# A change to a kernel

A Trainium2 kernel in raw Bass. Each change is traced through the code before it is run; then its result is given, and at the end why.

## The inputs

The reference program's inputs, by name, type and shape:

~~~text
L0_attn_a_x: float32 [8, 512, 256]
L0_attn_a_w_qkv: float32 [256, 768]
L0_attn_a_w_out: float32 [256, 256]
L0_attn_a_pos_bias: float32 [44, 16]
L0_attn_a_scale_embed: float32 [44, 16]
L0_attn_a_if_gain: float32 [16]
L0_attn_b_Wq: float32 [256, 256]
L0_attn_b_bq: float32 [256]
L0_attn_b_Wk: float32 [256, 256]
L0_attn_b_bk: float32 [256]
L0_attn_b_Wv: float32 [256, 256]
L0_attn_b_bv: float32 [256]
L0_attn_b_Wo: float32 [256, 256]
L0_attn_b_bo: float32 [256]
L0_ffn_enc_W: float32 [256, 512]
L0_ffn_enc_b: float32 [512]
L0_ffn_s2c_W: float32 [512, 64]
L0_ffn_s2c_b: float32 [64]
L0_ffn_rW1: float32 [64, 64]
L0_ffn_rb1: float32 [64]
L0_ffn_rW2: float32 [64, 8]
L0_ffn_rb2: float32 [8]
L0_ffn_We1: float32 [8, 64, 256]
L0_ffn_be1: float32 [8, 256]
L0_ffn_We2: float32 [8, 256, 64]
L0_ffn_be2: float32 [8, 64]
L0_ffn_c2s_W: float32 [64, 512]
L0_ffn_c2s_b: float32 [512]
L0_ffn_dec_W: float32 [512, 256]
L0_ffn_dec_b: float32 [256]
L0_ffn_ln_g: float32 [256]
L0_ffn_ln_b: float32 [256]
~~~

## The kernel

This version passes the check below. Parts that the changes do not touch are left out, as marked.

~~~python
import concourse.bass as bass
from concourse import mybir
from concourse.alu_op_type import AluOpType as ALU
from contextlib import ExitStack
from collections import namedtuple
import numpy as np
P = 128
NB, T, D = 8, 512, 256
TT = T // P
KD = D // P
H, HD = 16, 16
HS = 32
HPT = P // HD
NEAR = 41
SLOTS = [NEAR - 1 - s for s in range(NEAR)] + [96, 128, 384]
REF_OF = [NEAR - 1 - s for s in range(NEAR)] + [42, 41, 43]
J = len(SLOTS)
GROUP_J = [16, 16, 12]
NG = len(GROUP_J)
PAD = 384
BW = P + NEAR - 1
FF, M, E, EH = 512, 64, 8, 256
KF = FF // P
NEG = -1.0e30
EPS = 1e-5
PACK_A = [("ident", P), ("pos_bias", 2 * NG), ("w_qkv", KD * 3 * D), ("w_out_a", KD * D), ("gain", KD)]
PACK_B = [
# ... lines 28 to 32 left out
PACK_S = [("pair_sel", (E // 2) * P), ("slot_mask", 4 * HS), ("se", J), ("is_slot", NG * P), ("ahead", T), ("causal", P),
          ("causal_T", P), ("we1", E * EH)]
def columns(names):
    at, n = {}, 0
    for name, w in names:
        at[name] = (n, n + w)
        n += w
    return at, n
AT, KEPT_W = columns(PACK_A + PACK_B)
AT_S, SETUP_W = columns(PACK_S)
A_W = sum(w for _, w in PACK_A)
S_W = SETUP_W - E * EH
Call = namedtuple("Call", "stage i a b f batch")
IN_PAIR = {"A": 2, "B": 2, "F": 4}
SHARED = {"A": "AB", "B": "AB", "F": "F"}
NORM_PHASES = ["stats", "pow", "xn", "turn"]
TILES = [
# ... lines 50 to 54 left out
OUTPUTS = [("on", 0), ("on", 1), ("oNT", 0), ("pr", 0), ("on", 2), ("oNT", 1), ("pr", 1), ("on", 3), ("oNT", 2),
           ("pr", 2), ("oNT", 3), ("pr", 3)]
EXPERTS = [
# ... lines 58 to 61 left out
PHASES = {
# ... lines 63 to 68 left out
WEIGHTS = {
# ... lines 70 to 86 left out
SPAN = {"A": (0, 1), "B": (0, 1), "F": (0.056, 0.916)}
def merged(stages):
    order = []
    for s in stages:
        weights = WEIGHTS["F beside " + stages[0] if s == "F" else s]
        total, done = sum(weights), 0
        for name, w in zip(PHASES[s], weights, strict=True):
            done += w
            first, span = SPAN[s]
            order.append((first + span * done / total, s, name))
    return [(s, name) for _, s, name in sorted(order, key=lambda x: x[0])]
def together(**programs):
    ahead = {s: next(p, None) for s, p in programs.items()}
    for s, name in merged(list(programs)):
        if ahead[s] == name:
            ahead[s] = next(programs[s], None)
    assert not any(ahead.values()), ahead
BANKS = {"A": ([0, 1, 2, 3], [4]), "B": ([0, 1, 2, 3], [4]), "F": ([5, 6, 7], [])}
SHARE = [[(0,), (1,), (2,), (3,)], [(0,), (1,), (2,), (3,)], [(0, 1), (2, 3)], [(0, 1, 2, 3)]]
QUADS = H // 4
STEPS = [(g, k) for g in range(QUADS) for k in range(TT)]
MAX_FILLS = [[(3, 0)], [(2, 0), (0, 3 * P)], [(1, 0)]]
def plan():
    order = {"A": [("xnT", 0), ("xnT", 1)], "B": [("xnT", 0), ("xnT", 1)], "F": [("xnT", 0), ("xnT", 1)]}
    qkv = [("qk", m) for m in range(4)] + [("v", n) for n in range(2)]
    a = order["A"]
    a.extend(qkv + [("sT", g) for g in range(2 * NG)])
    for kind, i in TILES:
        if kind == "tS":
            a.extend([("tS", i, 0), ("tS", i, 1)])
        elif kind == "keys":
            a.extend([("pA", i, q) for q in range(4)] + [("pB", i, q) for q in range(2) if i > 0])
        elif kind != "p":
            a.append((kind, i))
    b = order["B"]
    b.extend(qkv)
    for h in range(H):
        b.extend([("S", h, n) for n in range(len(MAX_FILLS))])
        if h == HPT + 1:
            b.append(("mT", 0))
    b.append(("mT", 1))
    for n in range(len(STEPS) + 1):
        if n < len(STEPS):
            b.extend([("ST", *STEPS[n], m) for m in range(len(SHARE[STEPS[n][1]]))])
        if n > 0 and STEPS[n - 1][1] == 0:
            b.append(("oT", STEPS[n - 1][0]))
    b.extend(OUTPUTS)
    f = order["F"]
    f.extend([("enc", m) for m in range(KF)] + ["cont", "rh", "lg"] + EXPERTS)
    f.extend([("c2s", m) for m in range(KF)] + [("dec", n) for n in range(TT // 2)])
    fills, uses = {}, {}
    for s, names in order.items():
        turn, used, fills[s] = [0, 0], [0] * 8, {}
        for name in names:
            held = int(name[0] == "oT")
            bank = BANKS[s][held][turn[held] % len(BANKS[s][held])]
            turn[held] += 1
            fills[s][name] = (bank, used[bank])
            used[bank] += 1
        uses[s] = used
    return fills, uses
FILLS, USES = plan()
PRODUCTS = [(hf, g, col, r) for hf in range(2) for g in range(NG) for r in range(4) for col in range(GROUP_J[g] // 4)]
FIRST = [hf * J + 16 * g for hf in range(2) for g in range(NG)]
LAST = [n - 1 for n in FIRST[1:]] + [2 * J - 1]
def slot(n):
    _, g, col, r = PRODUCTS[n]
    return 16 * g + 4 * col + r
ATTN_SETUP = 11
DVE_SETUP = 25
PARITY = ("_even", "_odd")
NORM = {"var": 1, "rstd": 1, "xn_ready": TT}
SIGNALS = {
    "A": {
        **NORM, "x_loaded": 16, "vs_shifted": 64, "prod_made": 2 * J,
        "prod_used": 2 * J - len(LAST), "pa_ready": TT,
        "band_written_even": 16 * TT // 2, "band_written_odd": 16 * TT // 2,
        "band_read_even": 16 * TT // 2, "band_read_odd": 16 * TT // 2, "far_ready": TT, "oN_ready": TT,
        "dve_step": 22, "pool_step": 8,
    },
    "B": {
        **NORM, "hi_ready": 4, "r1_ready": 4, "mid_ready": 4, "lo_ready": 4,
        "split_written": 16 * 3, "stack_read": 16 * 13, "maxima_ready": 2,
        "maxima_written_even": 16, "maxima_written_odd": 16, "maxima_read_even": 16, "maxima_read_odd": 16,
        "pv_done": 12, "dve_step": 16,
    },
    "F": {
        **NORM, "var_2": 1, "rstd_2": 1, "lgd_ready": 1, "gexp_ready": 1, "gates_ready": 1, "dect_ready": TT,
        "moe_ready": 1, "cont_lo_ready": 1, "x_ready": 1, "dve_step": 21,
    },
}
def build(nc, x_dram, kept_dram, setup_dram, out_dram):
    fp32, bf16, fp32r = mybir.dt.float32, mybir.dt.bfloat16, mybir.dt.float32r
    ACT = mybir.ActivationFunctionType
    AX = mybir.AxisListType.X
    band_dram = nc.dram_tensor("band", (TT, P * (BW + 1) * H), fp32, kind="Internal").ap()
    maxima_dram = nc.dram_tensor("maxima", (2, 3, HPT, T), bf16, kind="Internal").ap()
    split_dram = nc.dram_tensor("splits", (3, 4 * P, T), bf16, kind="Internal").ap()
    ctx = ExitStack()
    with ctx:
        def sb(name, shape, dt=fp32):
            return ctx.enter_context(nc.sbuf_tensor(name, shape, dt))
        kept = sb("kept", [P, KEPT_W])
        x_in = sb("x_in", [P, TT, D])
# ... lines 191 to 198 left out
        V = sb("V", [P, TT, H, HS])
# ... lines 200 to 204 left out
        q_bias = sb("q_bias", [P, KD])
# ... lines 206 to 216 left out
        ARENA = {"AB": 15300, "F": 8890}
        arena = {k: sb("arena_" + k, [P, n]) for k, n in ARENA.items()}
        taken = {}
        def part(n, of="AB", at=None):
            a = taken.get(of, 0) if at is None else at
            taken[of] = a + n
            assert taken[of] <= ARENA[of], taken[of]
            return arena[of][:, a:a + n]
# ... lines 225 to 228 left out
        RD = 9
# ... lines 230 to 236 left out
        v_near = part((TT - 1) * H * HS).rearrange("p (i h d) -> p i h d", i=TT - 1, h=H)
        far = part(2 * D).rearrange("p (r h d) -> p r h d", r=2, h=H)
        far_t = part(D).rearrange("p (h d) -> p h d", h=H)
        mx = part(TT * H).rearrange("p (i h) -> p i h", i=TT)
        far_den = part(2 * H).rearrange("p (r h) -> p r h", r=2)
        qk32 = part(4 * T, at=0).rearrange("p (m t) -> p m t", m=4)
        split = part(4 * 3 * T // 2).bitcast(bf16).rearrange("p (m s t) -> p m s t", m=4, s=3)
        RS = 2
        p_T = part(RS * 4 * T, at=0).rearrange("p (r c q) -> p r c q", r=RS, c=4)
        oT_all = part(QUADS * T).rearrange("p (g t) -> p g t", g=QUADS)
        q_st = part(H * T // 2).bitcast(bf16).rearrange("p (h t) -> p h t", h=H)
        k_st = part(H * T // 2).bitcast(bf16).rearrange("p (h t) -> p h t", h=H)
        neg_max = part(TT * H).rearrange("p (h i) -> p h i", h=H)
# ... lines 250 to 254 left out
        RH = 8
# ... lines 256 to 281 left out
        def c(name, a=0, n=None):
            lo, hi = AT[name]
            return kept[:, lo + a:hi if n is None else lo + a + n]
        def c3(name, k):
            return c(name).rearrange("p (k n) -> p k n", k=k)
        def s_only(name):
            lo, hi = AT_S[name]
            return setup_only[:, lo:hi]
        ident = c("ident")
        w_qkv, w_out = c3("w_qkv", KD), c3("w_out_a", KD)
        wq, wk, wv, wo = (c3(n, KD) for n in ("wq", "wk", "wv", "wo"))
        enc_w, s2c_w, dec_w = c3("enc_w", KD), c3("s2c_w", KF), c3("dec_w", KF)
        we2 = c("we2").rearrange("p (e k m) -> p e k m", e=E, k=2)
        bank = [ctx.enter_context(nc.psum_tensor(f"bank{i}", [P, T], fp32)) for i in range(8)]
        full = [ctx.enter_context(nc.semaphore(f"bank{i}_full")) for i in range(8)]
        free = [ctx.enter_context(nc.semaphore(f"bank{i}_read")) for i in range(8)]
        sem = {s: {n: ctx.enter_context(nc.semaphore(f"{s}_{n}")) for n in names} for s, names in SIGNALS.items()}
        y_stored = [ctx.enter_context(nc.semaphore("y_stored" + x)) for x in PARITY]
        pack_a_loaded, pack_b_loaded, pack_s_loaded, setup_dve, setup_pool, setup_pe, setup_band = (
            ctx.enter_context(nc.semaphore(n)) for n in ("pack_a_loaded", "pack_b_loaded", "pack_s_loaded", "setup_dve",
                                                         "setup_pool", "setup_pe", "setup_band"))
        SETTLED = (pack_a_loaded, 16)
        def calls_before(u, s):
            return IN_PAIR[s], {"A": u.a, "B": u.b, "F": u.f}[s]
        def nth(u, name, k):
            per, (in_pair, ahead_) = SIGNALS[u.stage][name], calls_before(u, u.stage)
            return sem[u.stage][name], u.i * (in_pair * per) + (ahead_ * per + k)
        def fills_before(u, name):
            n, before = FILLS[u.stage][name]
            counts = [(calls_before(u, s), USES[s][n]) for s in SHARED[u.stage]]
            return n, sum(k * w for (k, _), w in counts), before + sum(a * w for (_, a), w in counts)
        def place(u, name, of=free):
            n, _ = FILLS[u.stage][name]
            return bank[n], of[n]
        def bank_full(u, name):
            n, per_pair, before = fills_before(u, name)
            return full[n], u.i * per_pair + (before + 1)
        def bank_read(u, name):
            n, per_pair, before = fills_before(u, name)
            return free[n], u.i * per_pair + (before + 2)
        def bank_free(u, name):
            n, per_pair, before = fills_before(u, name)
            return free[n], u.i * per_pair + (before + 1)
        def latest(u, names):
            fills = FILLS[u.stage]
            last = {fills[name][0]: name for name in sorted(names, key=lambda x: fills[x][1])}
            return list(last.values())
        def covered(u, name, others):
            return [x for x in latest(u, others) if FILLS[u.stage][x][0] != FILLS[u.stage][name][0]]
        def product_used(u, n):
            if n in LAST:
                return bank_full(u, ("sT", LAST.index(n)))
            return nth(u, "prod_used", sum(k not in LAST for k in range(n + 1)))
        def step_done(u, n):
            g, k = STEPS[n]
            return bank_full(u, ("oT", g)) if k == TT - 1 else nth(u, "pv_done", 3 * g + k + 1)
        def rows_of(dram, u):
            b = u.i * 2 + u.batch
            part_ = dram[b:b + 1] if isinstance(u.i, int) else dram[bass.ds(b, 1), :, :]
            return part_.rearrange("o (i p) n -> p (o i) n", p=P)
        PAIRS = NB // 2
        FIRST_A = Call("A", 0, 0, 0, 0, 0)
        def pair(i):
            return [(Call("A", i, 1, 0, 0, 1), Call("F", i, 0, 0, 0, 0)),
                    (Call("B", i, 2, 0, 0, 0), Call("F", i, 0, 0, 1, 1)),
                    (Call("B", i, 2, 1, 0, 1), Call("F", i, 0, 0, 2, 0)),
                    (Call("A", i, 2, 2, 0, 2), Call("F", i, 0, 0, 3, 1))]
        def rounds(engine, local, causal_, experts):
            def one(attn, moe_call):
                if attn.stage == "A":
                    together(A=local(attn), F=experts(moe_call))
                else:
                    together(B=causal_(attn), F=experts(moe_call))
# ... lines 355 to 365 left out
        def _(sp):
            def load_x(u, batch):
                sp.dma_start(x_in[:], rows_of(x_dram, u._replace(batch=batch))).then_inc(sem["A"]["x_loaded"], 16)
# ... lines 369 to 379 left out
            def local_attention(u):
                sp.wait_ge(*SETTLED)
                sp.wait_ge(*bank_read(u, ("v", 1)))
                vs_shifted = sem["A"]["vs_shifted"]
                sp.dma_start(v_96[0:96, 1:TT], V[32:P, 0:TT - 1]).then_inc(vs_shifted, 16)
# ... lines 385 to 388 left out
                for k, written in ((0, True), (1, True), (0, False), (1, False), (2, True), (2, False), (3, True),
                                   (3, False)):
                    sp.wait_ge(*SETTLED)
                    if written:
                        sp.wait_ge(*nth(u, "pa_ready", k + 1))
# ... lines 394 to 401 left out
                if not (isinstance(u.i, int) and 2 * u.i + u.batch == NB - 1):
                    sp.wait_ge(*SETTLED)
                    sp.wait_ge(*bank_read(u, ("pr", TT - 1)))
                    load_x(u, u.batch + 1)
            def causal_attention(u):
                for s in range(3):
                    sp.wait_ge(*SETTLED)
                    sp.wait_ge(*nth(u, ("hi_ready", "mid_ready", "lo_ready")[s], 4))
                    sp.dma_start(split_dram[s].rearrange("(m p) t -> p m t", p=P), split[:, :, s, :]
                                 ).then_inc(sem["B"]["split_written"], 16)
                sp.wait_ge(*SETTLED)
                sp.wait_ge(*nth(u, "split_written", 16 * 3))
                for slot_, parts in enumerate([(0, 0), (0, 1), (1, 0), (1, 1), (0, 2), (2, 0)]):
                    for half, st in enumerate([q_st, k_st]):
                        src = split_dram[parts[half], half * KD * P:(half + 1) * KD * P]
                        sp.dma_start(st[slot_ * HD:(slot_ + 1) * HD, :, :], src.rearrange("(h d) t -> d h t", d=HD)
                                     ).then_inc(sem["B"]["stack_read"], 16)
                sp.dma_start(k_st[6 * HD:6 * HD + 3, :, :].rearrange("p h (n t) -> p (h n) t", t=P),
                             ones_b[0:3, :].unsqueeze(1).broadcast_to([3, H * TT, P])
                             ).then_inc(sem["B"]["stack_read"], 16)
                for hf in range(2):
                    sp.wait_ge(*SETTLED)
                    sp.wait_ge(*bank_read(u, ("mT", hf)))
                    sp.dma_start(maxima_dram[hf].rearrange("s h t -> (s h) t"), max_T[0:3 * HPT, hf, :]
                                 ).then_inc(sem["B"]["maxima_written" + PARITY[hf]], 16)
                    sp.wait_ge(*SETTLED)
                    sp.wait_ge(*nth(u, "maxima_written" + PARITY[hf], 16))
                    sp.dma_start(q_st[6 * HD:6 * HD + 3, hf * HPT:(hf + 1) * HPT, :], maxima_dram[hf]
                                 ).then_inc(sem["B"]["maxima_read" + PARITY[hf]], 16)
            def store_y(u):
                sp.wait_ge(*SETTLED)
                sp.wait_ge(*nth(u, "x_ready", 1))
                sp.dma_start(rows_of(out_dram, u), x_of[u.batch][:]).then_inc(y_stored[u.batch], 16)
            def one(attn, moe_call):
                (local_attention if attn.stage == "A" else causal_attention)(attn)
                if moe_call.f >= 2:
                    store_y(moe_call)
# ... lines 439 to 450 left out
        def _(pool):
# ... lines 452 to 455 left out
            pool.wait_ge(setup_pool, 4)
            nc.gpsimd.memset(V[:, :, :, HD:HD + 1], 1.0).then_inc(setup_pool, 1)
            pool.wait_ge(setup_pool, 5)
            def power(u, norm, which=""):
                pool.wait_ge(*nth(u, "var" + which, 1))
                nc.gpsimd.tensor_tensor(norm.rstd[:], norm.var[:], minus_half[:], ALU.pow
                                        ).then_inc(sem[u.stage]["rstd" + which], 1)
            def local_attention(u):
                step = [0]
                def link(ins):
                    step[0] += 1
                    ins.then_inc(sem["A"]["pool_step"], 1)
                    pool.wait_ge(*nth(u, "pool_step", step[0]))
# ... lines 469 to 478 left out
                    def p_of(s):
                        return p_nat[:, i % 2, s, :].unsqueeze(2).broadcast_to([P, H, HD])
# ... lines 481 to 494 left out
            def causal_attention(u):
                yield "pow"
                power(u, norms["AB"])
            def experts(u):
                yield "pow"
                power(u, norms["F"])
                yield "pow_2"
                power(u, norms["F"], "_2")
# ... lines 503 to 506 left out
        def _(act):
            act.wait_ge(setup_dve, ATTN_SETUP)
            def read_xnT(u, norm):
                for k in range(KD):
                    act.wait_ge(*bank_full(u, ("xnT", k)))
                    ps, read = place(u, ("xnT", k))
                    nc.scalar.copy(norm.xnT[:, k, :], ps[:]).then_inc(read, 1)
            def read_oNT(u, i):
                act.wait_ge(*bank_full(u, ("oNT", i)))
                ps, read = place(u, ("oNT", i))
                nc.scalar.copy(oNT[:, i % 2, :, :], ps[:, 0:KD * P].rearrange("p (k t) -> p k t", k=KD)
                               ).then_inc(read, 1)
            def local_attention(u):
# ... lines 520 to 532 left out
                for g in range(2 * NG):
# ... lines 534 to 537 left out
                    nc.scalar.activation(sT[0:rows, g, :], ps[0:rows, :], ACT.Identity,
                                         bias=c("pos_bias", g, 1)[0:rows, :]).then_inc(read, 1)
                for kind, i in TILES:
                    if kind not in ("p", "keys", "oT", "oNT"):
                        continue
                    yield (kind, i)
                    if kind == "p":
                        act.wait_ge(*bank_read(u, ("tS", i, 0)))
                        act.wait_ge(*bank_read(u, ("tS", i, 1)))
                        nc.scalar.activation(p_nat[:, i % 2], p_nat[:, i % 2], ACT.Exp
                                             ).then_inc(sem["A"]["pa_ready"], 1)
# ... lines 549 to 554 left out
                    elif kind == "oT":
                        act.wait_ge(*bank_full(u, ("oT", i)))
                        ps, read = place(u, ("oT", i))
                        nc.scalar.copy(oTs[:, i % 2, :], ps[:]).then_inc(read, 1)
                    else:
                        read_oNT(u, i)
            def causal_attention(u):
                yield "turn"
                read_xnT(u, norms["AB"])
                yield "qkv"
                for m in range(4):
                    act.wait_ge(*bank_full(u, ("qk", m)))
                    ps, read = place(u, ("qk", m))
                    if m < KD:
                        nc.scalar.activation(qk32[:, m, :], ps[:], ACT.Identity, bias=q_bias[:, m:m + 1],
                                             scale=HD ** -0.5).then_inc(read, 1)
                    else:
                        nc.scalar.activation(qk32[:, m, :], ps[:], ACT.Identity, bias=c("bk", m - KD, 1)
                                             ).then_inc(read, 1)
                    act.wait_ge(*bank_read(u, ("qk", m)))
                    nc.scalar.copy(split[:, m, 0, :], qk32[:, m, :]).then_inc(sem["B"]["hi_ready"], 1)
                yield "split"
                for m in range(4):
                    act.wait_ge(*nth(u, "r1_ready", m + 1))
                    nc.scalar.copy(split[:, m, 1, :], qk32[:, m, :]).then_inc(sem["B"]["mid_ready"], 1)
                for hf in range(2):
                    yield ("max", HPT // 2) if hf == 0 else "maxT"
                    act.wait_ge(*bank_full(u, ("mT", hf)))
                    ps, read = place(u, ("mT", hf))
                    nc.scalar.copy(max_T[0:3 * HPT, hf, :], ps[0:3 * HPT, 0:T // 2].bitcast(bf16)).then_inc(read, 1)
                for n in range(len(STEPS) + 1):
                    yield ("step", n)
# ... lines 587 to 597 left out
                    if n > 0 and STEPS[n - 1][1] == TT - 1:
                        g = STEPS[n - 1][0]
                        act.wait_ge(*bank_full(u, ("oT", g)))
                        ps, read = place(u, ("oT", g))
                        nc.scalar.copy(oT_all[:, g, :], ps[:]).then_inc(read, 1)
                for i in range(TT):
                    yield ("oNT", i)
# ... lines 605 to 663 left out
        def _(dve):
            setup = [0]
            def once(ins):
                setup[0] += 1
                ins.then_inc(setup_dve, 1)
                dve.wait_ge(setup_dve, setup[0])
# ... lines 670 to 693 left out
            def link(u, ins):
                step[u.stage] += 1
                ins.then_inc(sem[u.stage]["dve_step"], 1)
                dve.wait_ge(*nth(u, "dve_step", step[u.stage]))
            def counted(u):
                assert step[u.stage] == SIGNALS[u.stage]["dve_step"], (u.stage, step)
# ... lines 700 to 716 left out
            def layer_norm(u, src, norm):
                yield from moments(u, src, norm, EPS)
                for i in range(TT):
                    nc.vector.tensor_scalar(norm.xn[:, i, :], src[:, i, :], norm.mv[:, i, 0:1], norm.rstd[:, i:i + 1],
                                            ALU.subtract, ALU.mult).then_inc(sem[u.stage]["xn_ready"], 1)
# ... lines 722 to 738 left out
            def normalise_local(u, i):
                dve.wait_ge(*bank_full(u, ("on", i)))
                ps, read = place(u, ("on", i))
                o = ps[:].rearrange("p (h d) -> p h d", h=H)
                link(u, nc.vector.tensor_tensor(den[:, i % 2, :], o[:, :, HD], far_den[:, i % 2], ALU.add))
                link(u, nc.vector.reciprocal(den[:, i % 2, :], den[:, i % 2, :]))
                dve.wait_ge(*nth(u, "far_ready", i + 1))
                on = oN[:, i % 2, :].rearrange("p (h d) -> p h d", h=H)
                nc.vector.tensor_tensor(on, o[:, :, 0:HD], far[:, i % 2], ALU.add).then_inc(read, 1)
                dve.wait_ge(*bank_read(u, ("on", i)))
                nc.vector.tensor_tensor(on, on, den[:, i % 2, :].unsqueeze(2).broadcast_to([P, H, HD]), ALU.mult
                                        ).then_inc(sem["A"]["oN_ready"], 1)
            def local_attention(u):
                step["A"] = 0
                yield from layer_norm(u, x_in, norms["AB"])
                for n in range(2 * J):
# ... lines 755 to 762 left out
                    nc.vector.tensor_tensor(prod[:, n % RD, :], qT[:, hf, :], kT[:, hf, at:at + T],
                                            ALU.mult).then_inc(sem["A"]["prod_made"], 1)
                for kind, i in TILES:
                    if kind not in ("tS", "keys", "on", "pr"):
# ... lines 767 to 782 left out
                    else:
# ... lines 784 to 787 left out
                        nc.vector.tensor_tensor(x_of[u.batch % 2][:, i, :], ps[:, 0:D], x_in[:, i, :], ALU.add
                                                ).then_inc(read, 1)
                dve.wait_ge(*bank_read(u, ("pr", TT - 1)))
                counted(u)
            def causal_attention(u):
                step["B"] = 0
                x_ = x_of[u.batch]
                yield from layer_norm(u, x_, norms["AB"])
                yield "qkv"
                for n in range(2):
                    dve.wait_ge(*bank_full(u, ("v", n)))
                    ps, read = place(u, ("v", n))
                    for i in range(2):
                        ins = nc.vector.tensor_tensor(
                            V[:, 2 * n + i, :, 0:HD], ps[:, i * D:(i + 1) * D].rearrange("p (h d) -> p h d", h=H),
                            c("bv").rearrange("p (h d) -> p h d", h=H), ALU.add)
                    ins.then_inc(read, 1)
                yield "split"
                for m in range(4):
                    dve.wait_ge(*nth(u, "hi_ready", m + 1))
                    nc.vector.tensor_tensor(qk32[:, m, :], qk32[:, m, :], split[:, m, 0, :], ALU.subtract
                                            ).then_inc(sem["B"]["r1_ready"], 1)
                for m in range(4):
                    dve.wait_ge(*nth(u, "mid_ready", m + 1))
                    nc.vector.tensor_tensor(split[:, m, 2, :], qk32[:, m, :], split[:, m, 1, :], ALU.subtract
                                            ).then_inc(sem["B"]["lo_ready"], 1)
                for h in range(H):
                    if h % 2 == 0:
                        yield ("max", h // 2)
                    for n, tiles in enumerate(MAX_FILLS):
                        dve.wait_ge(*bank_full(u, ("S", h, n)))
                        ps, read = place(u, ("S", h, n))
# ... lines 820 to 823 left out
                    if h % HPT == HPT - 1:
# ... lines 825 to 827 left out
                        for x in latest(u, [("S", h, n) for n in range(len(MAX_FILLS))]):
                            dve.wait_ge(*bank_read(u, x))
                        link(u, nc.vector.tensor_copy(max_parts[:, hf, :, 0, :], nm))
                        link(u, nc.vector.tensor_tensor(rest, nm, max_parts[:, hf, :, 0, :], ALU.subtract))
                        link(u, nc.vector.tensor_copy(max_parts[:, hf, :, 1, :], rest))
                        nc.vector.tensor_tensor(max_parts[:, hf, :, 2, :], rest, max_parts[:, hf, :, 1, :],
                                                ALU.subtract).then_inc(sem["B"]["maxima_ready"], 1)
                for kind, i in OUTPUTS:
                    if kind == "on":
# ... lines 837 to 842 left out
                        nc.vector.tensor_tensor(on, o[:, :, 0:HD], den[:, i % 2, :].unsqueeze(2).broadcast_to([P, H, HD]),
                                                ALU.mult).then_inc(read, 1)
                    elif kind == "pr":
                        yield (kind, i)
                        dve.wait_ge(*bank_full(u, ("pr", i)))
                        ps, read = place(u, ("pr", i))
                        nc.vector.tensor_tensor(x_[:, i, :], ps[:, 0:D], x_[:, i, :], ALU.add).then_inc(read, 1)
                        dve.wait_ge(*bank_read(u, ("pr", i)))
                        link(u, nc.vector.tensor_tensor(x_[:, i, :], x_[:, i, :], c("bo"), ALU.add))
                counted(u)
            def experts(u):
# ... lines 854 to 892 left out
                for p in range(E // 2):
# ... lines 894 to 900 left out
                    if p > 0:
                        dve.wait_ge(*bank_read(u, ("eo", p)))
                        ins = nc.vector.tensor_tensor(moe[:], moe[:], moe_t[:], ALU.add)
                        if p == E // 2 - 1:
# ... lines 905 to 931 left out
                once(nc.vector.memset(t[:], 0.0))
            once(nc.vector.memset(rh[M:M + 1, :], 1.0))
            dve.wait_ge(pack_b_loaded, 32)
            once(nc.vector.tensor_scalar(half_enc_b[:], c("enc_b"), 0.5, None, ALU.mult))
            once(nc.vector.tensor_scalar(half_c2s_b[:], c("c2s_b"), 0.5, None, ALU.mult))
            once(nc.vector.tensor_scalar(q_bias[:], c("bq"), HD ** -0.5, None, ALU.mult))
            once(nc.vector.tensor_scalar(c("s2c_w"), c("s2c_w"), 0.5, None, ALU.mult))
            once(nc.vector.tensor_scalar(c("dec_w"), c("dec_w"), 0.5, None, ALU.mult))
            we1_flat, rounded = we1[:].rearrange("p e n -> p (e n)"), arena["F"][:, SETUP_W:SETUP_W + E * EH]
            once(nc.vector.tensor_copy(rounded.bitcast(fp32r), s_only("we1")))
            once(nc.vector.tensor_copy(we1_flat[0:M, :], s_only("we1")[0:M, :]))
            once(nc.vector.tensor_tensor(we1_flat[M:P, :], s_only("we1")[M:P, :], rounded[M:P, :], ALU.subtract))
            dve.wait_ge(setup_pe, 2)
# ... lines 945 to 949 left out
        def _(pe):
            pe.wait_ge(setup_dve, ATTN_SETUP)
            pe.wait_ge(setup_pool, 5)
            def product(u, name, out, pairs, read=()):
                for x in covered(u, name, read):
                    pe.wait_ge(*bank_read(u, x))
                pe.wait_ge(*bank_free(u, name))
                ps, full_ = place(u, name, full)
                for n, (w, x) in enumerate(pairs):
                    ins = nc.tensor.matmul(out(ps), w, x, start=n == 0, stop=n == len(pairs) - 1)
                ins.then_inc(full_, 1)
            def turn_xn(u, norm):
                pe.wait_ge(*nth(u, "xn_ready", TT))
                for k in range(KD):
                    pe.wait_ge(*bank_free(u, ("xnT", k)))
                    ps, full_ = place(u, ("xnT", k), full)
                    for i in range(TT):
                        ins = nc.tensor.transpose(ps[:, i * P:(i + 1) * P], norm.xn[:, i, k * P:(k + 1) * P], ident)
                    ins.then_inc(full_, 1)
            def xnT_read(u):
                for x in latest(u, [("xnT", k) for k in range(KD)]):
                    pe.wait_ge(*bank_read(u, x))
            def queries_keys_values(u, w_of, v_of):
                xnT_read(u)
# ... lines 974 to 1006 left out
            def turn_scores(u, i):
                for hf in range(2):
                    for x in covered(u, ("tS", i, hf), [("sT", hf * NG + g) for g in range(NG)]):
                        pe.wait_ge(*bank_read(u, x))
                    pe.wait_ge(*bank_free(u, ("tS", i, hf)))
                    ps, full_ = place(u, ("tS", i, hf), full)
                    for g in range(NG):
                        rows = GROUP_J[g] * HPT
                        ins = nc.tensor.transpose(ps[:, g * P:g * P + rows], sT[0:rows, hf * NG + g, i * P:(i + 1) * P],
                                                  ident[0:rows, 0:rows])
                    ins.then_inc(full_, 1)
            def local_attention(u):
# ... lines 1019 to 1037 left out
                for kind, i in TILES:
# ... lines 1039 to 1062 left out
                    elif kind == "oT":
                        for x in covered(u, ("oT", i), [("pA", i, q) for q in range(4)]
                                         + [("pB", i, q) for q in range(2 if i > 0 else 0)]):
                            pe.wait_ge(*bank_read(u, x))
                        pe.wait_ge(*bank_free(u, ("oT", i)))
                        ps, full_ = place(u, ("oT", i), full)
# ... lines 1069 to 1080 left out
            def turn_maxima(u, hf):
                pe.wait_ge(*nth(u, "maxima_ready", hf + 1))
                pe.wait_ge(*bank_free(u, ("mT", hf)))
                ps, full_ = place(u, ("mT", hf), full)
                nc.tensor.matmul(ps[:, 0:P], ident_b[:], causal[:], start=True, stop=True)
                for i in range(TT):
                    ins = nc.tensor.transpose(ps[0:3 * HPT, i * P // 2:(i + 1) * P // 2].bitcast(bf16),
                                              max_parts[:, hf, i, :, :].rearrange("p s h -> p (s h)"), ident_b[:])
                ins.then_inc(full_, 1)
            def causal_attention(u):
# ... lines 1091 to 1093 left out
                queries_keys_values(u, lambda m, k: (wq, wk)[m // KD][:, k, (m % KD) * P:(m % KD + 1) * P],
                                    lambda k: wv[:, k, :])
                K = 6 * HD
                for h in range(H):
                    if h % 2 == 0:
                        yield ("max", h // 2)
                    if h == 0:
                        pe.wait_ge(*nth(u, "stack_read", 16 * 13))
                    for n, tiles in enumerate(MAX_FILLS):
                        pe.wait_ge(*bank_free(u, ("S", h, n)))
                        ps, full_ = place(u, ("S", h, n), full)
                        for i, at in tiles:
                            nc.tensor.matmul(ps[:, at:at + (i + 1) * P], q_st[0:K, h, i * P:(i + 1) * P],
                                             k_st[0:K, h, 0:(i + 1) * P], start=True, stop=False,
# ... lines 1108 to 1115 left out
                for n in range(len(STEPS) + 1):
                    yield ("step", n)
                    if n == 0:
                        for x in latest(u, [("v", 0), ("v", 1)]):
                            pe.wait_ge(*bank_read(u, x))
                    if n < len(STEPS):
                        g, k = STEPS[n]
                        w = T - k * P
                        if k == 0 and g % 2 == 0:
                            pe.wait_ge(*nth(u, "maxima_read" + PARITY[g // 2], 16))
                        for m, cols in enumerate(SHARE[k]):
                            pe.wait_ge(*bank_free(u, ("ST", g, k, m)))
                            ps, full_ = place(u, ("ST", g, k, m), full)
                            for at, col in enumerate(cols):
                                h = 4 * g + col
# ... lines 1131 to 1136 left out
                    if n > 0:
                        g, k = STEPS[n - 1]
                        w = T - k * P
                        for x in latest(u, [("ST", g, k, m) for m in range(len(SHARE[k]))]):
                            pe.wait_ge(*bank_read(u, x))
                        if k == 0:
                            pe.wait_ge(*bank_free(u, ("oT", g)))
                            ps_o, full_o = place(u, ("oT", g), full)
                        for col in range(4):
                            ins = nc.tensor.matmul(ps_o[HS * col:HS * (col + 1), k * P:T], V[:, k, 4 * g + col, :],
                                                   p_T[:, (n - 1) % RS, col, 0:w], start=k == 0, stop=k == TT - 1,
                                                   skip_group_check=True)
                        ins.then_inc(full_o if k == TT - 1 else sem["B"]["pv_done"], 1)
                for kind, i in OUTPUTS:
                    yield (kind, i)
# ... lines 1152 to 1229 left out
            ins.then_inc(setup_pe, 1)
            pe.wait_ge(setup_dve, DVE_SETUP)
            rounds(pe, local_attention, causal_attention, experts)
def lay_out(a):
    def rows(w, k):
        return w.reshape(k, P, -1).transpose(1, 0, 2).reshape(P, -1)
    def padded(w):
        out = np.zeros((P,) + w.shape[1:], np.float32)
        out[:w.shape[0]] = w
        return out.reshape(P, -1)
    def spread(v):
        return np.broadcast_to(v[None, :], (P, v.shape[0]))
    A, B, F = ({k[len(p):]: v for k, v in a.items() if k.startswith(p)} for p in ("L0_attn_a_", "L0_attn_b_", "L0_ffn_"))
# ... lines 1243 to 1248 left out
    bias = np.zeros((P, 2, NG), np.float32)
# ... lines 1250 to 1253 left out
            ahead[16 * g + j, :SLOTS[16 * g + j]] = NEG
            for hf in range(2):
                bias[at, hf, g] = A["pos_bias"][REF_OF[16 * g + j], hf * HPT:(hf + 1) * HPT]
    pair_ = np.zeros((P, E // 2, P), np.float32)
    for e in range(E):
        pair_[[e, E + e, 2 * E + e], e // 2, (e % 2) * M:(e % 2 + 1) * M] = 1.0
    parts = {
        "ident": np.eye(P, dtype=np.float32), "slot_mask": slot_mask, "is_slot": is_slot, "ahead": ahead,
        "pos_bias": bias,
        "se": np.tile(A["scale_embed"][REF_OF].T, (HPT, 1)), "w_qkv": rows(A["w_qkv"], KD),
        "w_out_a": rows(A["w_out"], KD), "gain": np.repeat(A["if_gain"], HD).reshape(KD, P).T,
        "wq": rows(B["Wq"], KD), "wk": rows(B["Wk"], KD), "wv": rows(B["Wv"], KD), "wo": rows(B["Wo"], KD),
        "bq": B["bq"].reshape(KD, P).T, "bk": B["bk"].reshape(KD, P).T, "bv": spread(B["bv"]), "bo": spread(B["bo"]),
        "enc_w": rows(F["enc_W"], KD), "enc_b": F["enc_b"].reshape(KF, P).T, "s2c_w": rows(np.concatenate([F["s2c_W"], F["s2c_W"]], axis=1), KF),
        "s2c_b": np.tile(F["s2c_b"], 2)[:, None], "rw1": padded(F["rW1"]), "rb1": padded(F["rb1"][:, None]),
        "rw2": padded(np.concatenate([F["rW2"], F["rb2"][None]])),
        "we1": np.tile(F["We1"].transpose(1, 0, 2), (2, 1, 1)), "be1": F["be1"].reshape(2 * E, P).T,
        "we2": F["We2"].reshape(E, 2, P, M).transpose(2, 0, 1, 3), "be2": F["be2"].reshape(E // 2, 2 * M).T,
        "c2s_w": np.concatenate([F["c2s_W"], F["c2s_W"]]), "c2s_b": F["c2s_b"].reshape(KF, P).T,
# ... lines 1273 to 1278 left out
    return tuple(np.concatenate([np.ascontiguousarray(parts[n]).reshape(P, w) for n, w in names], axis=1)
                 for names in (PACK_A + PACK_B, PACK_S))
def kernel(**inputs):
    import concourse.bacc as _bacc
    from concourse.bass_utils import run_bass_kernel_spmd as _run
    a = {k: np.asarray(v) for k, v in inputs.items()}
    kept, setup_ = lay_out(a)
    arrays = {"x": np.ascontiguousarray(a["L0_attn_a_x"]), "kept_pack": kept, "setup_pack": setup_}
    nc = _bacc.Bacc("TRN2", target_bir_lowering=False, num_devices=1)
    args = [nc.dram_tensor(n, v.shape, mybir.dt.float32, kind="ExternalInput").ap() for n, v in arrays.items()]
    args.append(nc.dram_tensor("out", (NB, T, D), mybir.dt.float32, kind="ExternalOutput").ap())
    build(nc, *args)
    r = _run(nc, [arrays], core_ids=[0])
    return r.results[0]["out"]
~~~

## The check

Each version is built for the chip and then run in the instruction-level simulator with its race detector on. The run must end, and the outputs must be finite and agree with the reference within bounds. A version can fail by a data race, a semaphore race, a deadlock, NaN or inf, wrong values, a read of memory that it has not written, or a refusal by the build. The simulator fills memory that was never written with NaN and refuses most reads of bytes that still belong to an earlier tile. The race detector takes semaphore waits and drains, with what follows from them, as order. Queue order serves between TensorE's matmuls and transposes, except in the row-tile case below; on another engine it does not order a compute instruction's write after an earlier compute instruction's read, whatever the distance. It also counts as data races, when nothing orders them, two engines on one PSUM bank and 32-partition quadrant, reads included; two matmuls from different row tiles of one tiling mode into one bank and quadrant; and two Pool instructions in which different Q7 cores both read or both write the same 16 partitions, the cores being counted from each operand's start partition. A wait on an engine's compute instruction covers its earlier compute instructions. Most reads of SBUF or PSUM bytes last written under another tensor's name are refused, padding included.

## Change 1, to the kernel above

~~~diff
--- before.py
+++ after.py
@@ -104,6 +104,7 @@
 BANKS = {"A": ([0, 1, 2, 3], [4]), "B": ([0, 1, 2, 3], [4]), "F": ([5, 6, 7], [])}
 SHARE = [[(0,), (1,), (2,), (3,)], [(0,), (1,), (2,), (3,)], [(0, 1), (2, 3)], [(0, 1, 2, 3)]]
 QUADS = H // 4
+STACK = [(0, 0), (0, 1), (0, 2), (1, 0), (1, 1), (2, 0)]
 STEPS = [(g, k) for g in range(QUADS) for k in range(TT)]
 MAX_FILLS = [[(3, 0)], [(2, 0), (0, 3 * P)], [(1, 0)]]
 def plan():
@@ -153,7 +154,7 @@
     _, g, col, r = PRODUCTS[n]
     return 16 * g + 4 * col + r
 ATTN_SETUP = 11
-DVE_SETUP = 25
+DVE_SETUP = 26
 PARITY = ("_even", "_odd")
 NORM = {"var": 1, "rstd": 1, "xn_ready": TT}
 SIGNALS = {
@@ -165,8 +166,8 @@
         "dve_step": 22, "pool_step": 8,
     },
     "B": {
-        **NORM, "hi_ready": 4, "r1_ready": 4, "mid_ready": 4, "lo_ready": 4,
-        "split_written": 16 * 3, "stack_read": 16 * 13, "maxima_ready": 2,
+        **NORM, "hi_ready": 4, "mid_ready": 4, "lo_ready": 4, "ones_set": 16,
+        "split_written": 16 * 2 * len(STACK), **{"stack_read_" + str(g): 32 for g in range(QUADS)}, "maxima_ready": 2,
         "maxima_written_even": 16, "maxima_written_odd": 16, "maxima_read_even": 16, "maxima_read_odd": 16,
         "pv_done": 12, "dve_step": 16,
     },
@@ -181,7 +182,7 @@
     AX = mybir.AxisListType.X
     band_dram = nc.dram_tensor("band", (TT, P * (BW + 1) * H), fp32, kind="Internal").ap()
     maxima_dram = nc.dram_tensor("maxima", (2, 3, HPT, T), bf16, kind="Internal").ap()
-    split_dram = nc.dram_tensor("splits", (3, 4 * P, T), bf16, kind="Internal").ap()
+    stack_dram = nc.dram_tensor("stacks", (2, len(STACK), P, KD * T), bf16, kind="Internal").ap()
     ctx = ExitStack()
     with ctx:
         def sb(name, shape, dt=fp32):
@@ -240,7 +241,7 @@
         mx = part(TT * H).rearrange("p (i h) -> p i h", i=TT)
         far_den = part(2 * H).rearrange("p (r h) -> p r h", r=2)
         qk32 = part(4 * T, at=0).rearrange("p (m t) -> p m t", m=4)
-        split = part(4 * 3 * T // 2).bitcast(bf16).rearrange("p (m s t) -> p m s t", m=4, s=3)
+        split = part(4 * 3 * T // 2).bitcast(bf16).rearrange("p (s m t) -> p s m t", m=4, s=3)
         RS = 2
         p_T = part(RS * 4 * T, at=0).rearrange("p (r c q) -> p r c q", r=RS, c=4)
         oT_all = part(QUADS * T).rearrange("p (g t) -> p g t", g=QUADS)
@@ -407,18 +408,23 @@
                 for s in range(3):
                     sp.wait_ge(*SETTLED)
                     sp.wait_ge(*nth(u, ("hi_ready", "mid_ready", "lo_ready")[s], 4))
-                    sp.dma_start(split_dram[s].rearrange("(m p) t -> p m t", p=P), split[:, :, s, :]
-                                 ).then_inc(sem["B"]["split_written"], 16)
-                sp.wait_ge(*SETTLED)
-                sp.wait_ge(*nth(u, "split_written", 16 * 3))
-                for slot_, parts in enumerate([(0, 0), (0, 1), (1, 0), (1, 1), (0, 2), (2, 0)]):
-                    for half, st in enumerate([q_st, k_st]):
-                        src = split_dram[parts[half], half * KD * P:(half + 1) * KD * P]
-                        sp.dma_start(st[slot_ * HD:(slot_ + 1) * HD, :, :], src.rearrange("(h d) t -> d h t", d=HD)
-                                     ).then_inc(sem["B"]["stack_read"], 16)
+                    for side in range(2):
+                        for slot_, parts in enumerate(STACK):
+                            if parts[side] == s:
+                                sp.dma_start(stack_dram[side, slot_].rearrange("p (m t) -> p m t", m=KD),
+                                             split[:, s, side * KD:(side + 1) * KD, :]
+                                             ).then_inc(sem["B"]["split_written"], 16)
                 sp.dma_start(k_st[6 * HD:6 * HD + 3, :, :].rearrange("p h (n t) -> p (h n) t", t=P),
                              ones_b[0:3, :].unsqueeze(1).broadcast_to([3, H * TT, P])
-                             ).then_inc(sem["B"]["stack_read"], 16)
+                             ).then_inc(sem["B"]["ones_set"], 16)
+                sp.wait_ge(*SETTLED)
+                sp.wait_ge(*nth(u, "split_written", 16 * 2 * len(STACK)))
+                for g in range(QUADS):
+                    for side, st in enumerate([q_st, k_st]):
+                        rows_ = stack_dram[side].rearrange("s p c -> (s p c)").rearrange(
+                            "(r h t) -> r h t", r=len(STACK) * HD, h=H)
+                        sp.dma_start(st[0:len(STACK) * HD, 4 * g:4 * g + 4, :], rows_[:, 4 * g:4 * g + 4, :]
+                                     ).then_inc(sem["B"]["stack_read_" + str(g)], 16)
                 for hf in range(2):
                     sp.wait_ge(*SETTLED)
                     sp.wait_ge(*bank_read(u, ("mT", hf)))
@@ -565,18 +571,13 @@
                 for m in range(4):
                     act.wait_ge(*bank_full(u, ("qk", m)))
                     ps, read = place(u, ("qk", m))
-                    if m < KD:
-                        nc.scalar.activation(qk32[:, m, :], ps[:], ACT.Identity, bias=q_bias[:, m:m + 1],
-                                             scale=HD ** -0.5).then_inc(read, 1)
-                    else:
-                        nc.scalar.activation(qk32[:, m, :], ps[:], ACT.Identity, bias=c("bk", m - KD, 1)
-                                             ).then_inc(read, 1)
-                    act.wait_ge(*bank_read(u, ("qk", m)))
-                    nc.scalar.copy(split[:, m, 0, :], qk32[:, m, :]).then_inc(sem["B"]["hi_ready"], 1)
+                    bias = q_bias[:, m:m + 1] if m < KD else c("bk", m - KD, 1)
+                    nc.scalar.activation(split[:, 0, m, :], ps[:], ACT.Identity, bias=bias
+                                         ).then_inc(sem["B"]["hi_ready"], 1)
                 yield "split"
                 for m in range(4):
-                    act.wait_ge(*nth(u, "r1_ready", m + 1))
-                    nc.scalar.copy(split[:, m, 1, :], qk32[:, m, :]).then_inc(sem["B"]["mid_ready"], 1)
+                    act.wait_ge(*bank_read(u, ("qk", m)))
+                    nc.scalar.copy(split[:, 1, m, :], qk32[:, m, :]).then_inc(sem["B"]["mid_ready"], 1)
                 for hf in range(2):
                     yield ("max", HPT // 2) if hf == 0 else "maxT"
                     act.wait_ge(*bank_full(u, ("mT", hf)))
@@ -794,6 +795,17 @@
                 x_ = x_of[u.batch]
                 yield from layer_norm(u, x_, norms["AB"])
                 yield "qkv"
+                for m in range(4):
+                    dve.wait_ge(*nth(u, "hi_ready", m + 1))
+                    ps, read = place(u, ("qk", m))
+                    nc.vector.scalar_tensor_tensor(
+                        out=qk32[:, m, :], in0=ps[:], scalar=q_bias[:, m:m + 1] if m < KD else c("bk", m - KD, 1),
+                        in1=split[:, 0, m, :], op0=ALU.add, op1=ALU.subtract).then_inc(read, 1)
+                yield "split"
+                for m in range(4):
+                    dve.wait_ge(*nth(u, "mid_ready", m + 1))
+                    nc.vector.tensor_tensor(split[:, 2, m, :], qk32[:, m, :], split[:, 1, m, :], ALU.subtract
+                                            ).then_inc(sem["B"]["lo_ready"], 1)
                 for n in range(2):
                     dve.wait_ge(*bank_full(u, ("v", n)))
                     ps, read = place(u, ("v", n))
@@ -802,15 +814,6 @@
                             V[:, 2 * n + i, :, 0:HD], ps[:, i * D:(i + 1) * D].rearrange("p (h d) -> p h d", h=H),
                             c("bv").rearrange("p (h d) -> p h d", h=H), ALU.add)
                     ins.then_inc(read, 1)
-                yield "split"
-                for m in range(4):
-                    dve.wait_ge(*nth(u, "hi_ready", m + 1))
-                    nc.vector.tensor_tensor(qk32[:, m, :], qk32[:, m, :], split[:, m, 0, :], ALU.subtract
-                                            ).then_inc(sem["B"]["r1_ready"], 1)
-                for m in range(4):
-                    dve.wait_ge(*nth(u, "mid_ready", m + 1))
-                    nc.vector.tensor_tensor(split[:, m, 2, :], qk32[:, m, :], split[:, m, 1, :], ALU.subtract
-                                            ).then_inc(sem["B"]["lo_ready"], 1)
                 for h in range(H):
                     if h % 2 == 0:
                         yield ("max", h // 2)
@@ -935,6 +938,7 @@
             once(nc.vector.tensor_scalar(half_enc_b[:], c("enc_b"), 0.5, None, ALU.mult))
             once(nc.vector.tensor_scalar(half_c2s_b[:], c("c2s_b"), 0.5, None, ALU.mult))
             once(nc.vector.tensor_scalar(q_bias[:], c("bq"), HD ** -0.5, None, ALU.mult))
+            once(nc.vector.tensor_scalar(c("wq"), c("wq"), HD ** -0.5, None, ALU.mult))
             once(nc.vector.tensor_scalar(c("s2c_w"), c("s2c_w"), 0.5, None, ALU.mult))
             once(nc.vector.tensor_scalar(c("dec_w"), c("dec_w"), 0.5, None, ALU.mult))
             we1_flat, rounded = we1[:].rearrange("p e n -> p (e n)"), arena["F"][:, SETUP_W:SETUP_W + E * EH]
@@ -1097,8 +1101,8 @@
                 for h in range(H):
                     if h % 2 == 0:
                         yield ("max", h // 2)
-                    if h == 0:
-                        pe.wait_ge(*nth(u, "stack_read", 16 * 13))
+                    if h % 4 == 0:
+                        pe.wait_ge(*nth(u, "stack_read_" + str(h // 4), 32))
                     for n, tiles in enumerate(MAX_FILLS):
                         pe.wait_ge(*bank_free(u, ("S", h, n)))
                         ps, full_ = place(u, ("S", h, n), full)
@@ -1121,6 +1125,8 @@
                     if n < len(STEPS):
                         g, k = STEPS[n]
                         w = T - k * P
+                        if n == 0:
+                            pe.wait_ge(*nth(u, "ones_set", 16))
                         if k == 0 and g % 2 == 0:
                             pe.wait_ge(*nth(u, "maxima_read" + PARITY[g // 2], 16))
                         for m, cols in enumerate(SHARE[k]):
@@ -1257,13 +1263,14 @@
     pair_ = np.zeros((P, E // 2, P), np.float32)
     for e in range(E):
         pair_[[e, E + e, 2 * E + e], e // 2, (e % 2) * M:(e % 2 + 1) * M] = 1.0
+    by_dim = np.arange(D).reshape(HPT, KD, HD).transpose(1, 2, 0).reshape(D)
     parts = {
         "ident": np.eye(P, dtype=np.float32), "slot_mask": slot_mask, "is_slot": is_slot, "ahead": ahead,
         "pos_bias": bias,
         "se": np.tile(A["scale_embed"][REF_OF].T, (HPT, 1)), "w_qkv": rows(A["w_qkv"], KD),
         "w_out_a": rows(A["w_out"], KD), "gain": np.repeat(A["if_gain"], HD).reshape(KD, P).T,
-        "wq": rows(B["Wq"], KD), "wk": rows(B["Wk"], KD), "wv": rows(B["Wv"], KD), "wo": rows(B["Wo"], KD),
-        "bq": B["bq"].reshape(KD, P).T, "bk": B["bk"].reshape(KD, P).T, "bv": spread(B["bv"]), "bo": spread(B["bo"]),
+        "wq": rows(B["Wq"][:, by_dim], KD), "wk": rows(B["Wk"][:, by_dim], KD), "wv": rows(B["Wv"], KD), "wo": rows(B["Wo"], KD),
+        "bq": B["bq"][by_dim].reshape(KD, P).T, "bk": B["bk"][by_dim].reshape(KD, P).T, "bv": spread(B["bv"]), "bo": spread(B["bo"]),
         "enc_w": rows(F["enc_W"], KD), "enc_b": F["enc_b"].reshape(KF, P).T, "s2c_w": rows(np.concatenate([F["s2c_W"], F["s2c_W"]], axis=1), KF),
         "s2c_b": np.tile(F["s2c_b"], 2)[:, None], "rw1": padded(F["rW1"]), "rb1": padded(F["rb1"][:, None]),
         "rw2": padded(np.concatenate([F["rW2"], F["rb2"][None]])),
~~~

### Trace

1. The hunks, in order.
- `STACK` lists the six (q part, k part) pairs in a new order. `DVE_SETUP` goes 25 → 26.
- `SIGNALS["B"]` drops `r1_ready` and `stack_read`, adds `ones_set` 16 and `stack_read_0..3` at 32 each, and sets `split_written` to 16·2·6 = 192.
- `split_dram` becomes `stack_dram` (2, 6, 128, 1024) bf16. `split` becomes s-major.
- SP writes each part straight into its stack slots, then the ones rows, then reads four head groups.
- ACT writes `split[:, 0]` from PSUM. DVE makes `qk32` with `scalar_tensor_tensor` and takes over the increment of `read`. The `v` block moves behind `split`.
- Setup scales `wq`. PE waits per head group and for `ones_set`. `lay_out` permutes the columns of Wq, Wk and their biases by `by_dim`.

2. Is the DRAM permutation right? `arange(256).reshape(8, 2, 16).transpose(1, 2, 0)` puts original column 32·hp + 16·m + d at new column 128·m + 8·d + hp. So tile m, partition 8d + hp holds head 2hp + m, dim d. The write sends partition p to row p of `stack_dram[side, slot_]`, with columns (m t). The flat offset is slot·131072 + d·8192 + hp·1024 + m·512 + t.
The read view `(r h t)`, r = 96, h = 16, t = 512, has offset r·8192 + h·512 + t. It matches with r = 16·slot + d and h = 2hp + m. First: slot 0, d 0, hp 0, m 0 gives r 0, head 0. Middle: slot 2, d 5, hp 3, m 1 gives r 37, head 7. Last: slot 5, d 15, hp 7, m 1 gives r 95, head 15. Heads keep their original numbers, so `V` and the output weights still agree. Biases get the same permutation before `reshape(KD, P).T`.

3. Do the slots pair correctly? Side 0 writes slot j when `parts[0] == s`, side 1 when `parts[1] == s`. For s = 0, q fills slots 0, 1, 2 and k fills 0, 3, 5. For s = 1, q fills 3, 4 and k fills 1, 4. For s = 2, q fills 5 and k fills 2. That is 12 DMAs, 192 increments, every slot once per side. The set of pairs equals the old set; only the summation order changes.

4. Scale: `wq` is multiplied by 16^-0.5 = 0.25 in setup, an exact power of two, and `q_bias` was already scaled. The activation drops `scale`, so q = 0.25·(Wq x) + 0.25·bq as before. `once` adds one increment and `DVE_SETUP` adds one; it stands after `dve.wait_ge(pack_b_loaded, 32)`, and PE enters `rounds` after `pe.wait_ge(setup_dve, DVE_SETUP)`. Whether a left-out setup line waits for an intermediate count above 11 cannot be read here.

5. PSUM in the qk phase. B's fills rotate over banks 0–3: xnT on 0, 1; qk on 2, 3, 0, 1; v on 2, 3; S(0,0) on 0. For qk 0, ACT waits `bank_full`, reads bank 2 and increments `hi_ready`. DVE waits `hi_ready` 1 and only then reads bank 2, so the two reads of one bank are ordered. DVE's instruction increments `read`, and PE's v 0 waits for it on bank 2; ACT's read is behind that through `hi_ready`. Each fill still gets exactly one `read` increment. For qk 3, bank 1, the same chain runs with `hi_ready` 4.

6. Is the new DVE operation legal? It has one tensor from PSUM (`ps`), one from SBUF (bf16), and a [P, 1] fp32 scalar, all from partition 0. The PSUM page of the Trainium skill allows one PSUM tensor input for VectorE. It computes (ps + bias) − hi in fp32. ACT computes the same ps + bias and rounds to bf16 in `split[:, 0]`; any last-bit difference falls into the residual.

7. Read-after-write for `qk32`: ACT's mid copy waits `bank_read(u, ("qk", m))`, which the DVE write increments. DVE's `split[:, 2]` waits `mid_ready` m + 1, which follows that write and ACT's write. On bank 2 the later v 0 increment comes from DVE after all mid waits, so the count of ACT's wait cannot be met by another increment first.

8. Overlays in the arena, in fp32 words: `qk32` 0–2048, `split` 2048–5120, `p_T` 0–4096, `oT_all` 4096–6144, `q_st` 6144–10240, `k_st` 10240–14336. Can DVE's new write of `qk32` meet an earlier reader? PE's earlier reads precede `bank_full`; DVE's own earlier reads precede `xn_ready`, which PE awaited before filling xnT and qk. ACT and then `hi_ready` carry that back. In the other direction, ACT's first `p_T` write follows ST, hence all `stack_read_g`, issued after SP saw `split_written` 192 and therefore after the reads of `split`. The `qk32` reads end before `lo_ready`.

9. The ones DMA is now issued before the `split_written` wait. Its target, `k_st` rows 96–98, was last read by ST products of the previous B call or used by A. SP has just waited `hi_ready` 4, whose chain runs through PE's new qk fills. PE's new `ones_set` wait at n = 0 covers the read in ST; S uses rows 0–95 only, through `K = 6 * HD`. The previous call's ones write is covered by the same wait.

10. Head groups: group g writes heads 4g to 4g+3 in both stacks, 2·16 = 32. PE waits at h = 0, 4, 8, 12 for groups 0 to 3. While PE reads heads 0–3, the DMA for heads 4–7 touches other bytes. The two DMAs share a semaphore, yet only the full 32 is awaited, which the DMA page of the Trainium skill requires. By step 0 all four groups are in.

11. `stack_dram` reuse: the next call's writes follow its `hi_ready`, which follows PE work after `stack_read_3`, hence after the old DRAM reads. Within a call, reads follow the wait for 192.

12. Can moving `v` close a cycle? PE's v 0 and v 1 need only `read` of qk 0 and qk 1, given in DVE's `qkv` phase. DVE's `split` needs ACT's mid copies, which need DVE's qkv work. `v` then drains banks 2 and 3 before S needs bank 2 at S(0,2). PE reads `V` after `latest(u, [("v", 0), ("v", 1)])`. Yield names and their order are unchanged, so `together` still advances alike. DVE adds no `link`, so `dve_step` 16 holds. The left-out parts of `queries_keys_values` and `causal_attention` cannot be checked for a use of the removed names.

13. Weighing: no fault is found on printed lines. The riskiest new access is DVE's read of the qk bank straight after ACT's, with the `qk32` write into bytes shared with `p_T`; `dve.wait_ge(*nth(u, "hi_ready", m + 1))` closes both. What doubt remains lies in unseen setup waits. The forecast is that the version passes.

Verdict before the run: it passes the check (chance of passing: 88 in 100).

### Result

The version passed the check. It also gave the right result on a Trainium2 chip.

## Why change 1 passed

A near version failed with a semaphore race:

~~~text
SemaphoreRace: PE (I-8531) waits for semaphore $140 B_stack_read >= 32, which can be met by SP (I-193) (incremented it to 16), SP (I-194) (incremented it to 32) and also by SP (I-199) (incremented it to 112), SP (I-200) (incremented it to 128): on hardware the wait may pass after either.
~~~

From that version to this one:

~~~diff
--- before.py
+++ after.py
@@ -168,5 +168,5 @@
     "B": {
         **NORM, "hi_ready": 4, "mid_ready": 4, "lo_ready": 4, "ones_set": 16,
-        "split_written": 16 * 2 * len(STACK), "stack_read": 16 * 2 * QUADS, "maxima_ready": 2,
+        "split_written": 16 * 2 * len(STACK), **{"stack_read_" + str(g): 32 for g in range(QUADS)}, "maxima_ready": 2,
         "maxima_written_even": 16, "maxima_written_odd": 16, "maxima_read_even": 16, "maxima_read_odd": 16,
         "pv_done": 12, "dve_step": 16,
@@ -425,5 +425,5 @@
                             "(r h t) -> r h t", r=len(STACK) * HD, h=H)
                         sp.dma_start(st[0:len(STACK) * HD, 4 * g:4 * g + 4, :], rows_[:, 4 * g:4 * g + 4, :]
-                                     ).then_inc(sem["B"]["stack_read"], 16)
+                                     ).then_inc(sem["B"]["stack_read_" + str(g)], 16)
                 for hf in range(2):
                     sp.wait_ge(*SETTLED)
@@ -1103,5 +1103,5 @@
                         yield ("max", h // 2)
                     if h % 4 == 0:
-                        pe.wait_ge(*nth(u, "stack_read", 16 * 2 * (h // 4 + 1)))
+                        pe.wait_ge(*nth(u, "stack_read_" + str(h // 4), 32))
                     for n, tiles in enumerate(MAX_FILLS):
                         pe.wait_ge(*bank_free(u, ("S", h, n)))
~~~

The place most easily broken is the early start of PE. It now begins the S products after `pe.wait_ge(*nth(u, "stack_read_" + str(h // 4), 32))`, while SP has all eight stack reads (four groups, two sides) in flight.

In the near version all eight raised `B_stack_read`. PE waited for 32, 64, 96 and 128. The message names the first of these: `>= 32` can be met by I-193 and I-194, the first two increments, or by I-199 and I-200, the last two. Issue order on SP does not fix which DMA lands first, so 32 did not prove that heads 0–3 were there.

This version gives each group its own semaphore, incremented by `"stack_read_" + str(g)`. Only that group's two DMAs can bring it to 32 within a call, so 32 means both landed.

The deciding rule is in the message and agrees with the Trainium skill's DMA page: one semaphore per in-flight slot, because early engine completions of a later DMA can fill the count.

The kernel before the change also put 13 DMAs on one `stack_read`, but PE waited once for `16 * 13` = 208, the total, which no subset can reach.

The trace in hindsight. The forecast was right. Step 10 decided the point that the near version failed on: it counted 2·16 = 32 per group and noted that only the full 32 is awaited. It did not ask whether another group's increments could meet that wait, and step 13 named the qk bank read as the riskiest access instead.

The offsets, the 12 DMAs with 192 increments, the bank rotation and the arena words all recount.

The result settles the doubts of steps 4 and 12 about unseen setup waits and `queries_keys_values`. Step 8's "ACT's first `p_T` write" rested on left-out lines.

To carry over. When one wait for the total of several DMAs is split into earlier partial waits, check that every increment a partial wait does not count is ordered after that wait or after the increments it counts; DMAs in flight together that different waits count need separate semaphores for that.
